# A change to a kernel

A Trainium2 kernel in raw Bass. Each change is traced through the code before it is run; then its result is given, and at the end why.

## The inputs

From the reference program:

~~~python
kernel_name = 'mk_gnn_resnorm_d4_gnn_r8_b8fc40'
~~~

The reference program's inputs, by name, type and shape:

~~~text
x: float32 [12500, 64]
src: int32 [200000]
dst: int32 [200000]
edge_attr_32: float32 [200000, 32]
edge_attr_64: float32 [200000, 64]
edge_attr_64_n2: float32 [200000, 64]
edge_attr_64_n3: float32 [200000, 64]
L0_gnn_Wq: float32 [64, 64]
L0_gnn_bq: float32 [64]
L0_gnn_Wk: float32 [64, 64]
L0_gnn_bk: float32 [64]
L0_gnn_Wv: float32 [64, 64]
L0_gnn_bv: float32 [64]
L0_gnn_Ws: float32 [64, 64]
L0_gnn_bs: float32 [64]
L0_gnn_Wg: float32 [192, 1]
L0_gnn_bg: float32 [1]
L0_gnn_ln_g: float32 [64]
L0_gnn_ln_b: float32 [64]
L0_gnn_prelu_a: float32 []
L1_gnn_W: float32 [64, 128]
L1_gnn_attn_l: float32 [2, 64]
L1_gnn_attn_r: float32 [2, 64]
L1_gnn_bn_gamma: float32 [64]
L1_gnn_bn_beta: float32 [64]
L2_gnn_W_msg: float32 [128, 64]
L2_gnn_W_q: float32 [128, 64]
L2_gnn_W_k: float32 [128, 64]
L2_gnn_W_out: float32 [64, 64]
L2_gnn_gamma: float32 [64]
L2_gnn_beta: float32 [64]
L3_gnn_msg_w1: float32 [2, 96, 64]
L3_gnn_msg_b1: float32 [2, 64]
L3_gnn_msg_w2: float32 [2, 64, 64]
L3_gnn_msg_b2: float32 [2, 64]
L3_gnn_upd_w1: float32 [128, 64]
L3_gnn_upd_b1: float32 [64]
L3_gnn_upd_w2: float32 [64, 64]
L3_gnn_upd_b2: float32 [64]
~~~

## The kernel

This version passes the check below. Parts that the changes do not touch are left out, as marked.

~~~python
from contextlib import ExitStack
import numpy as np
import concourse.bass as bass
from concourse import mybir
F32 = mybir.dt.float32
I32 = mybir.dt.int32
U32 = mybir.dt.uint32
ALU = mybir.AluOpType
ACT = mybir.ActivationFunctionType
AX = mybir.AxisListType
P = 128
J = 28
G = 7
QUAD = 4
FD = 64
HEADS = 8
FAR = -1.0e30
SKIPPED = 1.0e9
# ... lines 19 to 22 left out
def hold(e, sem, value, passed):
    e.wait_ge(sem, value)
    e.sem_inc(passed, 1)
def rows_of(i, b, size):
    return bass.ds(i * (2 * size) + b * size, size)
def bcast(ap, axis, n):
    a = ap.unsqueeze(axis)
    shape = list(a.shape)
    shape[axis] = n
    return a.to_broadcast(shape)
# ... lines 33 to 35 left out
        self.n_nodes = n_nodes
        self.edges_pp = ins["src"].shape[1]
        self.nodes_pp = ins["x"].shape[0] // P
# ... lines 39 to 41 left out
        self.groups = self.nodes_pp // G
# ... lines 43 to 47 left out
        self.qv_table = dram("qv_table", [n, 2 * FD])
        self.k_table = dram("k_table", [n, FD])
        self.k_edges = dram("k_edges", [e, FD])
# ... lines 51 to 60 left out
        self.aux = keep("aux_now", [P, self.nodes_pp, FD])
        self.same = keep("same", [P, self.edges_pp])
        self.pen = keep("pen", [P, self.edges_pp])
        self.node = keep("node_number", [P, self.nodes_pp])
        self.end_index = keep("end_index", [P, self.nodes_pp + 2 * G], U32)
        self.start_ix = keep("start_ix", [P, self.nodes_pp], U32)
        self.first_src = keep("first_src", [P, 2 * J], U32)
        self.live = keep("live", [P, self.nodes_pp])
        self.real = keep("real", [P, self.nodes_pp])
        self.degree = keep("degree", [P, self.nodes_pp])
        self.x_share = keep("x_share", [P, self.nodes_pp])
        self.mean_share = keep("mean_share", [P, self.nodes_pp])
        self.bias_share = keep("bias_share", [P, self.nodes_pp])
# ... lines 74 to 76 left out
        self.ident = keep("ident", [P, P])
# ... lines 78 to 82 left out
        self.first_index = keep("first_index", [P, 1], U32)
# ... lines 84 to 92 left out
        self.w_nodes = keep("w_nodes", [FD + 1, 4 * FD])
# ... lines 94 to 113 left out
def after(e, sem, n):
    if n > 0:
        e.wait_ge(sem, n)
def in_turn(groups, *stages, per=1):
    for step in range(per * (groups - 1) + max(lag for lag, _ in stages) + 1):
        for lag, stage in reversed(stages):
            g, off = divmod(step - lag, per)
            if off == 0 and 0 <= g < groups:
                stage(g)
def setup_phase(p, sems):
    nc, ins = p.nc, p.ins
    Q, T = p.find_rows // P, p.nodes_pp
    with ExitStack() as ctx:
        sb = lambda n, s, d=F32: ctx.enter_context(nc.sbuf_tensor(n, s, d))
        sem = lambda n: sems.enter_context(nc.semaphore(n))
# ... lines 129 to 139 left out
        row_ps = ctx.enter_context(nc.psum_tensor("row_ps", [P, T], F32))
# ... lines 141 to 143 left out
        def load(e, to, of):
            e.dma_start(to, of).then_inc(p.loaded, 16)
            p.loads += 16
        @block.sync
        def _(e):
# ... lines 149 to 152 left out
            for k, name in enumerate("qvks"):
                e.dma_start(p.w_nodes[0:FD, k * FD:(k + 1) * FD], ins[f"L0_gnn_W{name}"]).then_inc(p.x_in, 16)
                e.dma_start(p.w_nodes[FD:FD + 1, k * FD:(k + 1) * FD], ins[f"L0_gnn_b{name}"].unsqueeze(0))\
                    .then_inc(p.x_in, 16)
# ... lines 157 to 166 left out
        def _(e):
            e.dma_start(p.x[:, :, :], ins["x"].rearrange("(p t) f -> p t f", p=P)).then_inc(p.x_in, 16)
# ... lines 169 to 177 left out
        def _(e):
# ... lines 179 to 188 left out
            e.iota(p.node_i[:, :], pattern=[[1, T]], base=0, channel_multiplier=T).then_inc(before_in, 1)
# ... lines 190 to 223 left out
        def _(e):
            e.wait_ge(before_in, 2)
            for c in range(Q):
                e.wait_ge(cut, c + 1)
                e.matmul(row_ps[:, :], is_before[:, c, :], p.ones[:, 0:T], start=c == 0, stop=False)
                last = e.matmul(row_ps[:, :], is_holder[:, c, :], at_most[:, c, :], start=False,
                                stop=c == Q - 1)
            last.then_inc(added, 1)
def search_phase(p, sems):
    nc, ins = p.nc, p.ins
    W, T, groups = p.find_cols, p.nodes_pp, p.groups
    rounds = groups // 2
    half = (groups // 2 + 1) * G
    with ExitStack() as ctx:
        sb = lambda n, s, d=F32: ctx.enter_context(nc.sbuf_tensor(n, s, d))
        sem = lambda n: sems.enter_context(nc.semaphore(n))
# ... lines 240 to 243 left out
        shift = sb("shift", [P, P])
        ring = 4
        picked = sb("picked", [P, ring * G, W], I32)
        compared = sb("compared", [P, G, W])
        count = sb("found_count", [P, T])
        ends = sb("ends", [P, T])
        starts = sb("starts", [P, T])
        start_f = sb("start_f", [P, T])
        end_of_any = sb("end_of_any", [P, T])
        fix_f = sb("fix_f", [P, 1])
# ... lines 254 to 275 stand in the diff
        block = ctx.enter_context(nc.Block())
        @block.sync
        def _(e):
            def late(to, of):
                e.dma_start(to, of).then_inc(p.late, 16)
# ... lines 281 to 305 left out
            e.wait_ge(s_end, 1)
            e.dma_start(p.end_table.rearrange("(p t) a -> p (t a)", p=P), ends[:, :]).then_inc(s_endst, 16)
# ... lines 308 to 310 left out
        def _(e):
            for t in range(T):
                if t % G == 0:
                    after(e, s_counted, t // G - ring + 1)
                e.indirect_dma_start(picked[:, t % (ring * G), :], None, ins["dst_table"],
                                     bass.IndirectOffsetOnAxis(ap=p.row_u[:, t:t + 1], axis=0))\
# ... lines 317 to 329 stand in the diff
                    e.wait_ge(p.k_cleared, 16 * p.chunks)
                if t == half:
                    e.wait_ge(s_endst, 16)
                    e.indirect_dma_start(fix_f[:, :], None, p.end_table,
                                         bass.IndirectOffsetOnAxis(ap=p.first_index[:, 0:1], axis=0))\
                        .then_inc(s_fix, 16)
                    e.wait_ge(s_index, 2)
                if t == 0:
# ... lines 338 to 349 stand in the diff
                e.memset(tile[FD:FD + 1, :, :], 1.0)
            e.drain().then_inc(s_ones, 1)
            e.memset(dst_f[:, 0:1], -1.0)
# ... lines 353 to 364 stand in the diff
            e.drain()
            e.tensor_scalar(p.pen[:, :], p.same[:, :], -1.0, -FAR, ALU.add, ALU.mult)
            wg = p.param["L0_gnn_Wg"]
            e.tensor_tensor(p.gate_a[:, :], wg[:, 0:FD], wg[:, 2 * FD:3 * FD], ALU.add)
            e.tensor_tensor(p.gate_b[:, :], wg[:, FD:2 * FD], wg[:, 2 * FD:3 * FD], ALU.subtract)
# ... lines 370 to 379 left out
            e.tensor_copy(p.chain_t[:, :], ps_a[:, 3, :])
            e.tensor_copy(p.attn_l[:, :, :], ps_b[:, 0:2, 0:FD])
            e.tensor_copy(p.attn_r[:, :], ps_b[0:FD, 2, 0:2])
            e.memset(p.eps[:, 0:1], 1e-5)
# ... lines 384 to 444 stand in the diff
                e.drain()
                e.tensor_reduce(p.skip_gate[:, g:g + 2 * G], gated, AX.X, ALU.add)
                e.drain()
            e.tensor_copy(fix_lim[:, :], p.lim_i[:, :])
            e.tensor_reduce(chained[:, :], p.chain[:, :], AX.X, ALU.max)
            e.wait_ge(s_fix, 16)
            e.drain()
            e.tensor_tensor(fix_ok[:, :], fix_f[:, :], fix_lim[:, :], ALU.is_le)
# ... lines 453 to 459 left out
            e.tensor_scalar(fix_ok[:, :], fix_ok[:, :], -1.0, -SKIPPED, ALU.add, ALU.mult)
            e.drain()
            e.tensor_tensor(fix_f[:, :], fix_lim[:, :], fix_ok[:, :], ALU.add)
            e.drain()
# ... lines 464 to 469 stand in the diff
                ins_ = e.transpose(ps_a[0:FD, 1 + h, 0:FD], p.w1[:, h * FD:(h + 1) * FD],
                                   p.ident[0:FD, 0:FD])
            ins_.then_inc(from_pe, 1)
            e.wait_ge(to_pe, 2)
            e.transpose(ps_a[:, 3, :], p.chain[:, :], p.ident[:, :])
            for k in range(2):
                e.matmul(ps_b[:, k, 0:FD], att_wide[:, k, :], w1_t[:, k, :], start=True, stop=True)
            for k in range(2):
# ... lines 478 to 505 stand in the diff
                out = qv_out[g % outs]
                after(e, s_outst[g % outs], 32 * (g // outs))
                for k, part in enumerate(halves):
# ... lines 509 to 516 stand in the diff
                e.dma_start(p.qv_table.rearrange("(p t) f -> p t f", p=P)[:, now, :], out[:, :, :])\
                    .then_inc(s_outst[g % outs], 16)
# ... lines 519 to 525 stand in the diff
    def __init__(self, p, layer, ctx, gather_from, gather_into, parts=1, gathered=None):
        nc = p.nc
        self.p, self.k = p, layer
        self.heads, self.depth = p.shape[layer]
        self.width = p.width[layer]
        self.rounds = p.chunks // 2
        self.gather_from, self.gather_into = gather_from, gather_into
        tag = f"edge{layer}"
        self.sb = lambda n, s, d=F32: ctx.enter_context(nc.sbuf_tensor(f"{tag}_{n}", s, d))
        self.ps = lambda n, s: ctx.enter_context(nc.psum_tensor(f"{tag}_{n}", s, F32))
        self.sem = lambda n: ctx.enter_context(nc.semaphore(f"{tag}_{n}"))
# ... lines 537 to 544 left out
        self.begun = gathered is not None
        self.gathered = [[gathered[b]] if self.begun else [self.sem(f"gathered{b}_{c}") for c in range(parts)]
# ... lines 547 to 571 left out
    def sync(self, e, attrs):
# ... lines 573 to 576 left out
        def load(b, now):
            for tiles, of in attrs:
                e.dma_start(tiles[b], of[:, now, :]).then_inc(self.attr_in[b], 16)
        def store(b, now):
            e.dma_start(out[:, now, :], self.sums[b][:, :, :]).then_inc(self.stored[b], 16)
        for b in (0, 1):
            e.sem_inc(self.stored[b], 1)
            load(b, slice(b * J, (b + 1) * J))
        with e.Fori(0, self.rounds - 1) as i:
            for b in (0, 1):
                for c in range(self.parts):
                    self.wait_part(e, i, b, c)
                load_index(b, bass.ds(i * (2 * J) + (2 + b) * J, J))
                hold(e, self.attr_free[b], at(i, 1, 1), self.passed)
                load(b, bass.ds(i * (2 * J) + (2 + b) * J, J))
                hold(e, self.ready[b], at(i, 1, 1), self.passed)
                store(b, rows_of(i, b, J))
        for b in (0, 1):
            e.wait_ge(self.ready[b], self.rounds)
            store(b, slice((2 * self.rounds - 2 + b) * J, (2 * self.rounds - 1 + b) * J))
        for b in (0, 1):
            e.wait_ge(self.stored[b], 16 * self.rounds + 1)
# ... lines 599 to 611 stand in the diff
    def wait_part(self, e, i, b, c):
        columns = J // self.parts
        e.wait_ge(self.gathered[b][c], at(i, 16 * columns, 16 * columns))
    def wait_gathered(self, e, i, b):
        self.wait_part(e, i, b, 0)
# ... lines 617 to 624 left out
    def clear_carries(self, e):
        for b in (0, 1):
            e.sem_inc(self.val_free[b], 1)
# ... lines 628 to 638 left out
    def running_softmax(self, e, i, b):
# ... lines 640 to 647 left out
        e.tensor_tensor(self.decay_arg[:, :, :], self.lag, peak[:, :, 1:], ALU.subtract).then_inc(self.to_exp, 1)
    def exponentials(self, e, i, b, decay):
        e.wait_ge(self.to_exp, at(i, 2, 1 + b))
        rows = decay.shape[2]
        e.activation(self.weight, self.weight_arg[:, :, :], ACT.Exp).then_inc(self.weighed, 1)
        e.activation(self.weights(b), self.weight_arg[:, :, :], ACT.Exp)
        for n in range(self.heads):
            last = e.activation(decay[:, n, :, 1:], bcast(self.decay_arg[:, n, :], 1, rows), ACT.Exp)
        last.then_inc(self.decayed, 1)
# ... lines 657 to 661 left out
        now = self.val[b][:, first:first + n, :].rearrange("p f j -> p (f j)")
        return e.tensor_tensor_scan(out=now, data0=keep[:, 0:n, :].rearrange("p f j -> p (f j)"), data1=now,
                                    initial=0.0, op0=ALU.mult, op1=ALU.add)
    def lay_out(self, e, i, b):
# ... lines 666 to 670 left out
        e.activation(self.sums[b][:, :, 0:n], self.val[b][:, :, 1:].rearrange("p f j -> p j f"), ACT.Copy)\
# ... lines 672 to 677 left out
def edge_phase_0(p):
    nc = p.nc
    rows = 17
    with ExitStack() as ctx:
        tiles = p.qv_tiles
        ph = EdgePhase(p, 0, ctx, p.qv_table, lambda b, j: tiles[b][:, j, :], gathered=p.qv_gathered)
        k_in = [ph.sb(f"k{b}", [P, J, FD]) for b in (0, 1)]
        k_rows = ph.sb("k_rows", [P, FD, J + 1])
        k_ps = ph.ps("k_ps", [P, 1024])[:, 0:32 * (J + 1)].rearrange("p (f j) -> p f j", f=32)
        mask = ph.ps("mask", [P, 512])[:, 0:16 * (J + 1)].rearrange("p (f j) -> p f j", f=16)
        decay = ph.ps("decay", [P, 4, 512])[:, :, 0:rows * (J + 1)].rearrange("p h (f j) -> p h f j", f=rows)
# ... lines 689 to 698 stand in the diff
            ph.gpsimd(e)
        @block.vector
        def _(e):
            e.memset(k_rows[:, :, 0], 0.0)
            e.memset(mask[:, :, 0], 0.0)
# ... lines 704 to 706 left out
            with e.Fori(0, ph.rounds) as i:
                for b in (0, 1):
                    q = tiles[b][:, :, 0:FD].rearrange("p j f -> p f j")
                    e.wait_ge(k_turned, at(i, 2, 1 + b))
                    for half in (0, 1):
                        for part in (0, 1):
                            first = 32 * half + 16 * part
                            e.tensor_tensor_scan(
                                out=k_ps[:, 16 * part:16 * part + 16, :].rearrange("p f j -> p (f j)"),
# ... lines 716 to 765 left out
def edge_phase_1(p):
    nc = p.nc
    rows = 17
    with nc.reset_on_exit(), ExitStack() as ctx:
        g = [ctx.enter_context(nc.sbuf_tensor(f"g{b}", [P, J, FD], F32)) for b in (0, 1)]
        ph = EdgePhase(p, 1, ctx, p.x_tables[0], lambda b, j: g[b][:, j, :])
# ... lines 772 to 791 left out
        def _(e):
# ... lines 793 to 795 left out
            e.sem_inc(bond_used, 1)
# ... lines 797 to 835 left out
        def _(e):
            def lay_bond(i, b, k):
                ph.wait_attrs(e, i if k < 2 else i + 1, b, 1)
                e.wait_ge(bond_used, at(i, 2, k + 1))
                e.activation(bond_ps[:, :, :], bond[b][:, :, :], ACT.Copy).then_inc(bonded, 1)
# ... lines 841 to 853 left out
def edge_phase_2(p):
    nc = p.nc
    quads = J // QUAD
    per = 2 * quads
    rows = 13
    with nc.reset_on_exit(), ExitStack() as ctx:
        se = [ctx.enter_context(nc.sbuf_tensor(f"se{b}", [P, J, P], F32)) for b in (0, 1)]
        ph = EdgePhase(p, 2, ctx, p.x_tables[1], lambda b, j: se[b][:, j, 0:FD], quads)
# ... lines 862 to 871 left out
        qo_ps = ctx.enter_context(nc.psum_tensor("qo_ps", [P, 2, P], F32))
        ps = lambda n: ctx.enter_context(nc.psum_tensor(n, [P, QUAD, P], F32))
# ... lines 874 to 892 left out
        def _(e):
            e.sem_inc(multiplied, 2)
            def turn(i, b, c):
                n = b * quads + c
                u = n % 2
                ph.wait_part(e, i, b, c)
                e.wait_ge(moved, at(i, per, n + 1))
                for j in range(QUAD):
                    e.transpose(se_ps[u][:, j, :], se[b][:, QUAD * c + j, :], p.ident[:, :])
                for s, tile in enumerate((qr, qe)):
                    for half in range(2):
                        j = QUAD * c + 2 * half
                        last = e.transpose(q_ps[u][:, 2 * s + half, :],
                                           tile[b][:, j:j + 2, :].rearrange("p a f -> p (a f)"), p.ident[:, :])
                last.then_inc(turned, 1)
                if c == quads - 1:
                    e.drain().then_inc(ph.rows_free[b], 1)
                    e.drain().then_inc(ph.attr_free[b], 1)
            def multiply(i, b, c):
                n = b * quads + c
                u = n % 2
                e.wait_ge(moved, at(i, per, n + 3))
                e.wait_ge(taken, at(i, per, n + 2))
                e.wait_ge(scored, at(i, per, n + 1))
                for j in range(QUAD):
                    e.matmul(mk_ps[u][:, j, :], se_t[u][:, j, :], p.w2_mk[:, :], start=True, stop=True)
                for half in range(2):
                    e.matmul(qo_ps[:, half, :], q_t[u][:, half, :], p.w2_qr[:, :], start=True, stop=False)
                    last = e.matmul(qo_ps[:, half, :], q_t[u][:, 2 + half, :], p.w2_qe[:, :],
                                    start=False, stop=True)
                last.then_inc(multiplied, 1)
# ... lines 924 to 933 left out
        def _(e):
            e.sem_inc(moved, 2)
            e.sem_inc(taken, 2)
            def move(i, b, c):
                n = b * quads + c
                u = n % 2
                e.wait_ge(turned, at(i, per, n + 1))
                e.wait_ge(multiplied, at(i, per, n + 1))
                e.activation(se_t[u][:, :, :], se_ps[u][:, :, :], ACT.Copy)
                e.activation(q_t[u][:, :, :], q_ps[u][:, :, :], ACT.Copy).then_inc(moved, 1)
            def take(i, b, c):
                n = b * quads + c
                u = n % 2
                e.wait_ge(multiplied, at(i, per, n + 3))
                e.wait_ge(scored, at(i, per, n + 1))
# ... lines 949 to 952 left out
            def chunk(i, b, before):
                e.wait_ge(ph.rows_free[b], at(i, 1, 1))
                ph.wait_attrs(e, i, b, 3)
                e.activation(se[b][:, :, FD:], eh[b][:, :, :], ACT.Copy).then_inc(joined, 1)
# ... lines 957 to 973 left out
        def _(e):
            e.sem_inc(scored, 2)
# ... lines 976 to 986 left out
            e.sem_inc(msg_free, 1)
            with e.Fori(0, ph.rounds) as i:
                for b in (0, 1):
                    for c in range(quads):
                        n = b * quads + c
                        u = n % 2
                        e.wait_ge(taken, at(i, per, n + 3))
# ... lines 994 to 1011 left out
def edge_phase_3(p):
    nc = p.nc
    quads = J // QUAD
    per = 2 * quads
    K = 97
    with nc.reset_on_exit(), ExitStack() as ctx:
        comb = [ctx.enter_context(nc.sbuf_tensor(f"comb{b}", [P, J, K], F32)) for b in (0, 1)]
        ph = EdgePhase(p, 3, ctx, p.x_tables[2], lambda b, j: comb[b][:, j, 0:FD], quads)
# ... lines 1020 to 1022 left out
        ps = lambda n: ctx.enter_context(nc.psum_tensor(n, [P, QUAD, P], F32))
# ... lines 1024 to 1038 left out
        def _(e):
            e.sem_inc(multiplied, 2)
            def turn(i, b, c):
                n = b * quads + c
                ph.wait_part(e, i, b, c)
                e.wait_ge(moved, at(i, per, n + 1))
                for j in range(QUAD):
                    last = e.transpose(t_ps[n % 2][0:K, j, :], comb[b][:, QUAD * c + j, :], p.ident[:, :])
                last.then_inc(turned, 1)
                if c == quads - 1:
                    e.drain().then_inc(ph.rows_free[b], 1)
            def multiply(i, b, c):
                n = b * quads + c
                e.wait_ge(moved, at(i, per, n + 3))
                e.wait_ge(taken, at(i, per, n + 1))
                for j in range(QUAD):
                    last = e.matmul(h_ps[n % 2][:, j, :], comb_t[n % 2][:, j, :], p.w3_hidden[:, :],
                                    start=True, stop=True)
                last.then_inc(multiplied, 1)
# ... lines 1058 to 1066 left out
        def _(e):
            e.sem_inc(moved, 2)
            e.sem_inc(taken, 2)
            for b in (0, 1):
                e.activation(comb[b][:, :, K - 1:], p.ones[:, 0:J].unsqueeze(2), ACT.Copy)
            def move(i, b, c):
                n = b * quads + c
                e.wait_ge(turned, at(i, per, n + 1))
                e.wait_ge(multiplied, at(i, per, n + 1))
                e.activation(comb_t[n % 2][:, :, :], t_ps[n % 2][0:K, :, :], ACT.Copy).then_inc(moved, 1)
            def take(i, b, c):
                n = b * quads + c
                e.wait_ge(multiplied, at(i, per, n + 3))
                e.activation(ph.val[b][:, :, 1 + QUAD * c:1 + QUAD * (c + 1)],
                             h_ps[n % 2][:, :, :].rearrange("p j f -> p f j"), ACT.Relu).then_inc(taken, 1)
            def chunk(i, b, before):
                e.wait_ge(ph.rows_free[b], at(i, 1, 1))
                ph.wait_attrs(e, i, b, 1)
                e.activation(comb[b][:, :, FD:K - 1], ea[b][:, :, :], ACT.Copy).then_inc(joined, 1)
# ... lines 1086 to 1101 left out
        def _(e):
            ph.clear_carries(e)
            e.memset(mask[:, :, 0], 0.0)
            with e.Fori(0, ph.rounds) as i:
                for b in (0, 1):
# ... lines 1107 to 1109 left out
                    e.wait_ge(taken, at(i, per, (b + 1) * quads + 2))
# ... lines 1111 to 1114 left out
def fix_phase(p, layer):
# ... lines 1116 to 1118 left out
    with nc.reset_on_exit(), ExitStack() as ctx:
        sb = lambda n, s, dt=F32: ctx.enter_context(nc.sbuf_tensor(f"fix{layer}_{n}", s, dt))
        sem = lambda n: ctx.enter_context(nc.semaphore(f"fix{layer}_{n}"))
        row = sb("row", [P, w])
# ... lines 1123 to 1127 left out
        ps = ctx.enter_context(nc.psum_tensor(f"fix{layer}_ps", [P, n, P], F32))
        ps_t = ctx.enter_context(nc.psum_tensor(f"fix{layer}_ps_t", [P, n, P], F32))
        ps_s = ctx.enter_context(nc.psum_tensor(f"fix{layer}_ps_s", [P, 130], F32))
        got, ready, done, v2a, a2v = sem("got"), sem("ready"), sem("done"), sem("v2a"), sem("a2v")
# ... lines 1132 to 1175 left out
        def _(e):
            if h:
                e.wait_ge(v2p, 1)
                for k in range(h):
                    last = e.matmul(ps[:, k, :], wide[:, k, :], p.ident[:, :], start=True, stop=True)
                last.then_inc(p2v, 1)
                e.wait_ge(a2v, 1)
                for k in range(h):
                    last = e.transpose(ps_t[:, k, :], wide[:, k, :], p.ident[:, :])
                last.then_inc(p2v, 1)
                e.wait_ge(v2p, 2)
                for k in range(h):
                    s = slice(k * (d + 1), (k + 1) * (d + 1))
                    last = e.matmul(ps_s[:, s], turned[:, k, :], p.carry[:, s], start=True, stop=True)
# ... lines 1190 to 1193 left out
class NodePhase:
    def __init__(self, p, layer, ctx):
        nc = p.nc
        self.p, self.layer, self.groups = p, layer, p.groups
        T = p.nodes_pp
        tag = f"node{layer}"
        self.sb = lambda n, s, d=F32: ctx.enter_context(nc.sbuf_tensor(f"{tag}_{n}", s, d))
        self.sem = lambda n: ctx.enter_context(nc.semaphore(f"{tag}_{n}"))
        self.ps = lambda n, s: ctx.enter_context(nc.psum_tensor(f"{tag}_{n}", s, F32))
        self.rows = self.sb("rows", [P, T, p.width[layer]])
# ... lines 1204 to 1219 left out
    def shares(self, e, g, share, heads, depth):
        now = self.now(g)
        rows = self.rows[:, now, 0:heads * (depth + 1)].rearrange("p t (h d) -> p t h d", h=heads)
# ... lines 1223 to 1229 left out
        self.ph, self.square = ph, square
        sem = lambda n: ph.sem(f"{name}_{n}")
# ... lines 1232 to 1241 left out
        now = self.ph.now(g)
# ... lines 1243 to 1251 left out
    def turn_over(self, e, g, live=None):
# ... lines 1253 to 1277 left out
class Product:
    def __init__(self, ph, name, wide, cols):
        self.ph, self.wide, self.cols = ph, wide, cols
# ... lines 1281 to 1284 left out
        sem = lambda n: ph.sem(f"{name}_{n}")
        self.given, self.turned, self.moved = sem("given"), sem("turned"), sem("moved")
        self.done, self.used = sem("done"), sem("used")
    def turn(self, e, g, tile):
        e.wait_ge(self.given, g + 1)
        after(e, self.moved, g)
        for t in range(G):
            last = e.transpose(self.t_ps[0:self.wide, t // QUAD, t % QUAD, :], tile[:, t, :],
                               self.ph.p.ident[:, :])
        last.then_inc(self.turned, 1)
    def move(self, e, g, how=ACT.Copy):
        e.wait_ge(self.turned, g + 1)
        after(e, self.done, g - 1)
        to, wide = self.tile_t[g % 2], self.wide
        e.activation(to[0:wide, 0:QUAD, :], self.t_ps[0:wide, 0, :, :], how)
        e.activation(to[0:wide, QUAD:G, :], self.t_ps[0:wide, 1, 0:G - QUAD, :], how).then_inc(self.moved, 1)
    def multiply(self, e, g, w):
        e.wait_ge(self.moved, g + 1)
        after(e, self.used, g - 1)
        for t in range(G):
            last = e.matmul(self.h_ps[g % 2][:, t, :], self.tile_t[g % 2][0:w.shape[0], t, :], w[:, :],
# ... lines 1306 to 1310 left out
class PairProduct:
    def __init__(self, ph, name, banks=None):
        self.ph = ph
# ... lines 1314 to 1316 left out
        sem = lambda n: ph.sem(f"{name}_{n}")
        self.given, self.turned, self.moved = sem("given"), sem("turned"), sem("moved")
        self.done, self.used = sem("done"), sem("used")
    def clear(self, e):
        e.memset(self.t_ps[FD:P, G // 2, :], 0.0)
    def turn(self, e, g, tile):
        e.wait_ge(self.given, g + 1)
        after(e, self.moved, g)
        for k in range(G // 2):
            e.transpose(self.t_ps[:, k, :], tile[:, 2 * k:2 * k + 2, :].rearrange("p t f -> p (t f)"),
                        self.ph.p.ident[:, :])
        e.transpose(self.t_ps[0:FD, G // 2, :], tile[:, G - 1, :], self.ph.p.ident[:, :]).then_inc(self.turned, 1)
    def move(self, e, g, how=ACT.Copy, **args):
        e.wait_ge(self.turned, g + 1)
        after(e, self.done, g - 1)
        e.activation(self.tile_t[g % 2][:, :, :], self.t_ps[:, :, :], how, **args).then_inc(self.moved, 1)
    def multiply(self, e, g, w):
        e.wait_ge(self.moved, g + 1)
        after(e, self.used, g - 1)
        for k in range(QUAD):
            last = e.matmul(self.h_ps[g % 2][:, k, :], self.tile_t[g % 2][:, k, :], w[:, :], start=True, stop=True)
# ... lines 1338 to 1341 left out
def node_phase_0(p):
    nc = p.nc
    T, groups = p.nodes_pp, p.groups
    with nc.reset_on_exit(), ExitStack() as ctx:
        ph = NodePhase(p, 0, ctx)
# ... lines 1347 to 1356 left out
        s_first, s_last = ph.sem("first"), ph.sem("last")
# ... lines 1358 to 1367 left out
        def _(e):
            ph.gather(e)
            for t in range(T):
                if t % G == 0:
                    e.wait_ge(er_ready, t // G + 1)
                e.indirect_dma_start(p.er_edges, bass.IndirectOffsetOnAxis(ap=p.start_ix[:, t:t + 1], axis=0),
                                     er[:, t, :], None, bounds_check=p.n_edges - 1,
                                     oob_is_err=False).then_inc(sent, 16)
# ... lines 1376 to 1390 left out
        def _(e):
# ... lines 1392 to 1396 left out
            def take_er(g):
                e.activation(er[:, ph.now(g), :], times_attn.result(e, g), ACT.Copy).then_inc(times_attn.used, 1)
# ... lines 1399 to 1408 left out
        def _(e):
# ... lines 1410 to 1451 left out
            def finish(g):
                second.scale(e, g, p.x[:, ph.now(g), :])
                e.drain().then_inc(times_attn.given, 1)
                e.sem_inc(ph.finished, 1)
# ... lines 1456 to 1462 left out
def node_phase_1(p):
    nc = p.nc
    T, groups = p.nodes_pp, p.groups
    ring = 3
    even, odd = float((T // G) * QUAD) / T, float((T // G) * (QUAD - 1)) / T
    rows_n, nodes_n = float(p.n_rows), float(p.n_nodes)
    with nc.reset_on_exit(), ExitStack() as ctx:
        ph = NodePhase(p, 1, ctx)
# ... lines 1471 to 1486 left out
        done, kept, counted = ph.sem("done"), ph.sem("kept"), ph.sem("counted")
# ... lines 1488 to 1499 left out
        def _(e):
            def turn(g):
                e.wait_ge(given, g + 1)
                after(e, moved, g)
                for t in range(G):
                    last = e.transpose(t_ps[:, t % 2, t // 2, :], agg[g % ring][:, t, :], p.ident[:, :])
                last.then_inc(turned, 1)
            def multiply(g):
                e.wait_ge(moved, g + 1)
                after(e, kept, g - 1)
                to, of = h_ps[g % 2], tile_t[g % 2]
                e.matmul(to[:, :, :], w_pair[:, 0, :], of[:, 0, :, :], start=True, stop=False)
                e.matmul(to[:, 0:QUAD - 1, :], w_pair[:, 1, :], of[:, 1, 0:QUAD - 1, :], start=False, stop=True)\
                    .then_inc(done, 1)
            def turn_back(g):
                e.wait_ge(lit, g + 1)
                after(e, taken, g - 1)
                for k in range(QUAD):
                    last = e.matmul(back_ps[g % 2][:, k, :], held[:, g, k, :], centred[:, :], start=True, stop=True)
                last.then_inc(back, 1)
# ... lines 1520 to 1526 left out
        def _(e):
            def move(g):
                e.wait_ge(turned, g + 1)
                after(e, done, g - 1)
                to = tile_t[g % 2]
                e.activation(to[:, 0, :, :], t_ps[:, 0, :, :], ACT.Copy)
                e.activation(to[:, 1, 0:QUAD - 1, :], t_ps[:, 1, 0:QUAD - 1, :], ACT.Copy).then_inc(moved, 1)
            def keep(g):
                e.wait_ge(done, g + 1)
                e.activation(held[:, g, :, :], h_ps[g % 2][:, :, :], ACT.Copy).then_inc(kept, 1)
# ... lines 1537 to 1548 left out
        def _(e):
            halves = (slice(0, FD), slice(FD, P))
# ... lines 1551 to 1570 left out
            def count(g):
# ... lines 1572 to 1616 left out
def node_phase_2(p):
    nc = p.nc
    T, groups = p.nodes_pp, p.groups
    early = groups - 2
    with nc.reset_on_exit(), ExitStack() as ctx:
        ph = NodePhase(p, 2, ctx)
# ... lines 1623 to 1651 left out
        def _(e):
# ... lines 1653 to 1655 left out
            def finish(g):
                second.act_scale(e, g, p.x[:, ph.now(g), :]).then_inc(times_next.given, 1)
                e.sem_inc(ph.finished, 1)
# ... lines 1659 to 1714 left out
def node_phase_3(p):
    nc = p.nc
    T, groups = p.nodes_pp, p.groups
    early = groups - 2
    with nc.reset_on_exit(), ExitStack() as ctx:
        ph = NodePhase(p, 3, ctx)
# ... lines 1721 to 1739 left out
        def _(e):
# ... lines 1741 to 1743 left out
            e.transpose(times_w.t_ps[0:FD, 0, 1, :], p.msg_bias[:, :], p.ident[:, :]).then_inc(w_turned, 1)
# ... lines 1745 to 1770 left out
        def _(e):
# ... lines 1772 to 1813 left out
            in_turn(groups,
# ... lines 1815 to 1818 left out
                    (12, finish), per=2)
def gnn_program(nc, ins, out, n_nodes):
    with ExitStack() as top:
        p = Program(nc, ins, out, n_nodes, top)
# ... lines 1823 to 1828 stand in the diff
                p.dst_i = early_sb("dst_i", [P, p.edges_pp], I32)
                p.node_i = early_sb("node_i", [P, p.nodes_pp], I32)
                p.lim_i = early_sb("lim_i", [P, 1], I32)
                p.before = early_sb("before", [P, P])
                p.att_cols = early_sb("att_cols", [FD, 4])
                p.row = early_sb("found_row", [P, p.nodes_pp])
                p.row_u = early_sb("found_row_u", [P, p.nodes_pp], U32)
                early_sem = lambda n: sems.enter_context(nc.semaphore(n))
                p.dst_in, p.x_in = early_sem("dst_in"), early_sem("x_in")
                p.loaded, p.loads = early_sem("weights_loaded"), 0
                p.k_cleared = early_sem("k_cleared")
                p.late, p.lates = early_sem("late_weights"), 0
                setup_phase(p, sems)
                search_phase(p, sems)
# ... lines 1843 to 1854 left out
def laid_out(inputs, edges_pp, nodes_pp, find):
    n_nodes, n_edges = inputs["x"].shape[0], inputs["src"].shape[0]
# ... lines 1857 to 1873 left out
def kernel(**inputs):
    import concourse.bacc as bacc
    from concourse.bass_utils import run_bass_kernel_spmd
    n_nodes, n_edges = inputs["x"].shape[0], inputs["src"].shape[0]
    edges_pp = -(-n_edges // (P * 2 * J)) * 2 * J
    nodes_pp = -(-(n_nodes + 1) // (P * 2 * G)) * 2 * G
# ... lines 1880 to 1887 left out
~~~

## The check

Each version is built for the chip and then run in the instruction-level simulator with its race detector on. The run must end, and the outputs must be finite and agree with the reference within bounds. A version can fail by a data race, a semaphore race, a deadlock, NaN or inf, wrong values, a read of memory that it has not written, or a refusal by the build. The simulator fills memory that was never written with NaN and refuses most reads of bytes that still belong to an earlier tile.

## Change 1, to the kernel above

~~~diff
--- before.py
+++ after.py
@@ -254,22 +254,22 @@
         fix_lim = sb("fix_lim", [P, 1])
         fix_ok = sb("fix_ok", [P, 1])
         chained = sb("chained", [P, 1])
-        firsts = sb("k_firsts", [P, FD])
-        k_all = sb("k_all", [P, T, FD])
+        firsts, k_all = p.firsts, p.k_all
         outs = 4
         x_t = [sb(f"x_t{b}", [FD + 1, G, P]) for b in (0, 1)]
         qv_out = [sb(f"qv_out{u}", [P, G, 2 * FD]) for u in range(outs)]
         ps_a = ctx.enter_context(nc.psum_tensor("setup_ps_a", [P, 4, P], F32))
         ps_b = ctx.enter_context(nc.psum_tensor("setup_ps_b", [P, 4, P], F32))
+        node_ps = ps_b[:, 3, 1:1 + T]
         xt_ps = ctx.enter_context(nc.psum_tensor("xt_ps", [P, 2, QUAD, P], F32))
         proj_ps = ctx.enter_context(nc.psum_tensor("proj_ps", [P, 2 * QUAD, 4 * FD], F32))
         to_pe, from_pe = sem("setup_to_pe"), sem("setup_from_pe")
         s_got = [sem(f"s_got{g}") for g in range(groups)]
         s_end, s_endst, s_last, s_shifted = sem("s_end"), sem("s_endst"), sem("s_last"), sem("s_shifted")
         s_index, s_fix = sem("s_index"), sem("s_fix")
-        s_sent, s_first, s_done = sem("s_sent"), sem("s_first"), sem("s_done")
         s_ones, s_xps, s_xt = sem("s_ones"), sem("s_xps"), sem("s_xt")
         s_proj, s_taken, s_out = sem("s_proj"), sem("s_taken"), sem("s_out")
+        s_skip, s_skipped = sem("s_skip"), sem("s_skipped")
         s_outst = [sem(f"s_outst{u}") for u in range(outs)]
         halves = [slice(0, QUAD), slice(QUAD, G)]
         er_cleared, s_counted = sem("er_cleared"), sem("s_counted")
@@ -317,13 +317,13 @@
                     .then_inc(s_got[t // G], 16)
             for u in range(outs):
                 e.wait_ge(s_outst[u], 32 * (1 + (groups - 1 - u) // outs))
-            for b in (0, 1):
-                for j in range(J):
-                    e.indirect_dma_start(p.qv_tiles[b][:, j, :], None, p.qv_table,
-                                         bass.IndirectOffsetOnAxis(ap=p.first_src[:, b * J + j:b * J + j + 1], axis=0))\
-                        .then_inc(p.qv_gathered[b], 16)
+            e.wait_ge(p.loaded, p.loads)
+            for n in range(p.begun):
+                e.indirect_dma_start(p.qv_tiles[n // J][:, n % J, :], None, p.qv_table,
+                                     bass.IndirectOffsetOnAxis(ap=p.first_src[:, n:n + 1], axis=0))\
+                    .then_inc(p.qv_gathered[n // J], 16)
             e.indirect_dma_start(firsts[:, :], None, p.k_table,
-                                 bass.IndirectOffsetOnAxis(ap=p.first_index[:, 0:1], axis=0)).then_inc(s_first, 16)
+                                 bass.IndirectOffsetOnAxis(ap=p.first_index[:, 0:1], axis=0)).then_inc(p.k_first, 16)
             for t in [*range(1, T), 0]:
                 if t == 1:
                     e.wait_ge(s_index, 1)
@@ -338,12 +338,7 @@
                     e.wait_ge(s_index, 3)
                 e.indirect_dma_start(p.k_edges, bass.IndirectOffsetOnAxis(ap=p.start_ix[:, t:t + 1], axis=0),
                                      k_all[:, t, :], None, bounds_check=p.n_edges - 1,
-                                     oob_is_err=False).then_inc(s_sent, 16)
-            e.wait_ge(s_first, 16)
-            e.wait_ge(s_sent, 16 * T)
-            e.dma_start(p.k_edges.rearrange("(p j) f -> p j f", p=P)[:, 0, :], firsts[:, :])\
-                .then_inc(s_done, 16)
-            e.wait_ge(s_done, 16)
+                                     oob_is_err=False).then_inc(p.k_sent, 16)
         @block.vector
         def _(e):
             for tile in x_t:
@@ -353,12 +348,67 @@
             e.wait_ge(p.dst_in, 16)
             e.tensor_copy(dst_f[:, 1:], p.dst_i[:, :])
             e.tensor_copy(p.node[:, :], p.node_i[:, :])
+            e.tensor_copy(node_ps[:, :], p.node_i[:, :])
             e.memset(shift[:, 0:1], 0.0)
             e.tensor_copy(shift[:, 1:P], p.ident[:, 0:P - 1])
             e.drain()
             e.tensor_copy(p.first[:, :], dst_f[:, 1:2])
             e.tensor_copy(p.first_index[:, :], p.dst_i[:, 0:1])
             e.tensor_copy(tail_wide[:, :], dst_f[:, p.edges_pp:].to_broadcast([P, P]))
+            def ends_of(g):
+                now = slice(g * G, (g + 1) * G)
+                e.wait_ge(s_got[g], 16 * G)
+                of = slice(g % ring * G, (g % ring + 1) * G)
+                e.tensor_tensor(compared[:, :, :], picked[:, of, :], bcast(node_ps[:, now], 2, W), ALU.is_le)
+                e.drain().then_inc(s_counted, 1)
+                e.tensor_reduce(count[:, now], compared[:, :, :], AX.X, ALU.add)
+                e.drain()
+            def indices(now):
+                e.tensor_tensor(end_of_any[:, now], ends[:, now], starts[:, now], ALU.is_gt)
+                e.drain()
+                e.tensor_scalar(start_f[:, now], end_of_any[:, now], -1.0, -SKIPPED, ALU.add, ALU.mult)
+                e.tensor_tensor(count[:, now], starts[:, now], end_of_any[:, now], ALU.mult)
+                e.drain()
+                e.tensor_tensor(start_f[:, now], start_f[:, now], count[:, now], ALU.add)
+                e.drain()
+                e.tensor_copy(p.start_ix[:, now], start_f[:, now])
+                e.drain().then_inc(s_index, 1)
+            for g in range(half // G):
+                ends_of(g)
+            e.scalar_tensor_tensor(ends[:, 0:half], p.row[:, 0:half], float(W), count[:, 0:half], ALU.mult, ALU.add)
+            e.drain()
+            e.tensor_copy(starts[:, 1:half], ends[:, 0:half - 1])
+            e.drain()
+            indices(slice(1, half))
+            for g in range(half // G, groups):
+                ends_of(g)
+            e.scalar_tensor_tensor(ends[:, half:], p.row[:, half:], float(W), count[:, half:], ALU.mult, ALU.add)
+            e.drain().then_inc(s_end, 1)
+            e.sem_inc(s_last, 1)
+            e.tensor_copy(starts[:, half:], ends[:, half - 1:T - 1])
+            e.wait_ge(s_shifted, 1)
+            e.tensor_copy(starts[:, 0:1], ps_b[:, 3, 0:1])
+            e.drain()
+            indices(slice(half, T))
+            indices(slice(0, 1))
+            e.tensor_scalar(p.real[:, :], p.node[:, :], float(p.n_nodes), None, ALU.is_lt)
+            e.tensor_tensor(p.degree[:, :], ends[:, :], starts[:, :], ALU.subtract)
+            e.drain()
+            e.tensor_tensor(p.degree[:, :], p.degree[:, :], p.real[:, :], ALU.mult)
+            e.tensor_scalar(count[:, :], ends[:, :], -1.0, 0.0, ALU.add, ALU.max)
+            e.drain()
+            e.tensor_scalar(p.live[:, :], p.degree[:, :], 0.0, None, ALU.is_gt)
+            e.tensor_copy(p.end_index[:, 0:T], count[:, :])
+            e.memset(p.end_index[:, T:], 0)
+            e.drain()
+            e.tensor_scalar(p.x_share[:, :], p.live[:, :], -1.0, 2.0, ALU.mult, ALU.add)
+            e.tensor_scalar(p.mean_share[:, :], p.degree[:, :], 1e-8, None, ALU.add)
+            e.drain()
+            e.reciprocal(p.mean_share[:, :], p.mean_share[:, :])
+            e.drain()
+            e.tensor_tensor(p.bias_share[:, :], p.mean_share[:, :], p.degree[:, :], ALU.mult)
+            e.drain()
+            e.tensor_tensor(p.mean_share[:, :], p.mean_share[:, :], p.live[:, :], ALU.mult)
             e.wait_ge(p.loaded, p.loads)
             e.tensor_copy(att_wide[:, :, :], bcast(p.att_cols[:, 0:2], 2, P)).then_inc(to_pe, 1)
             e.tensor_tensor(p.same[:, :], dst_f[:, 1:], dst_f[:, 0:p.edges_pp], ALU.is_equal)
@@ -384,61 +434,7 @@
             e.memset(p.eps[:, 1:2], 1e-6)
             b2 = p.param["L3_gnn_msg_b2"]
             e.tensor_tensor(p.msg_bias[:, :], b2[:, 0:FD], b2[:, FD:], ALU.add)
-            def ends_of(g):
-                now = slice(g * G, (g + 1) * G)
-                e.wait_ge(s_got[g], 16 * G)
-                of = slice(g % ring * G, (g % ring + 1) * G)
-                e.tensor_tensor(compared[:, :, :], picked[:, of, :], bcast(p.node[:, now], 2, W), ALU.is_le)
-                e.drain().then_inc(s_counted, 1)
-                e.tensor_reduce(count[:, now], compared[:, :, :], AX.X, ALU.add)
-                e.drain()
-            def indices(now):
-                e.tensor_tensor(end_of_any[:, now], ends[:, now], starts[:, now], ALU.is_gt)
-                e.drain()
-                e.tensor_scalar(start_f[:, now], end_of_any[:, now], -1.0, -SKIPPED, ALU.add, ALU.mult)
-                e.tensor_tensor(count[:, now], starts[:, now], end_of_any[:, now], ALU.mult)
-                e.drain()
-                e.tensor_tensor(start_f[:, now], start_f[:, now], count[:, now], ALU.add)
-                e.drain()
-                e.tensor_copy(p.start_ix[:, now], start_f[:, now])
-                e.drain().then_inc(s_index, 1)
-            for g in range(half // G):
-                ends_of(g)
-            e.scalar_tensor_tensor(ends[:, 0:half], p.row[:, 0:half], float(W), count[:, 0:half], ALU.mult, ALU.add)
-            e.drain()
-            e.tensor_copy(starts[:, 1:half], ends[:, 0:half - 1])
-            e.drain()
-            indices(slice(1, half))
-            for g in range(half // G, groups):
-                ends_of(g)
-            e.scalar_tensor_tensor(ends[:, half:], p.row[:, half:], float(W), count[:, half:], ALU.mult, ALU.add)
-            e.drain().then_inc(s_end, 1)
-            e.sem_inc(s_last, 1)
-            e.tensor_copy(starts[:, half:], ends[:, half - 1:T - 1])
-            e.wait_ge(s_shifted, 1)
-            e.tensor_copy(starts[:, 0:1], ps_b[:, 3, 0:1])
-            e.drain()
-            indices(slice(half, T))
-            indices(slice(0, 1))
-            e.tensor_scalar(p.real[:, :], p.node[:, :], float(p.n_nodes), None, ALU.is_lt)
-            e.tensor_tensor(p.degree[:, :], ends[:, :], starts[:, :], ALU.subtract)
-            e.drain()
-            e.tensor_tensor(p.degree[:, :], p.degree[:, :], p.real[:, :], ALU.mult)
-            e.tensor_scalar(count[:, :], ends[:, :], -1.0, 0.0, ALU.add, ALU.max)
-            e.drain()
-            e.tensor_scalar(p.live[:, :], p.degree[:, :], 0.0, None, ALU.is_gt)
-            e.tensor_copy(p.end_index[:, 0:T], count[:, :])
-            e.memset(p.end_index[:, T:], 0)
-            e.drain()
-            e.tensor_scalar(p.x_share[:, :], p.live[:, :], -1.0, 2.0, ALU.mult, ALU.add)
-            e.tensor_scalar(p.mean_share[:, :], p.degree[:, :], 1e-8, None, ALU.add)
-            e.drain()
-            e.reciprocal(p.mean_share[:, :], p.mean_share[:, :])
-            e.drain()
-            e.tensor_tensor(p.bias_share[:, :], p.mean_share[:, :], p.degree[:, :], ALU.mult)
-            e.drain()
-            e.tensor_tensor(p.mean_share[:, :], p.mean_share[:, :], p.live[:, :], ALU.mult)
-            e.wait_ge(s_taken, 2 * groups)
+            e.wait_ge(s_skipped, groups)
             for g in range(0, T, 2 * G):
                 gated = compared.rearrange("p t w -> p (t w)")[:, 0:2 * G * FD].rearrange("p (t f) -> p t f", f=FD)
                 e.tensor_tensor(gated, p.aux[:, g:g + 2 * G, :], bcast(p.gate_a[:, :], 1, 2 * G), ALU.mult)
@@ -464,6 +460,33 @@
             e.tensor_copy(p.fix_to[:, :], fix_f[:, :])
         @block.tensor
         def _(e):
+            e.wait_ge(p.x_in, 16 * 9)
+            e.wait_ge(s_ones, 1)
+            def turn(g):
+                after(e, s_xt, g)
+                for t in range(G):
+                    last = e.transpose(xt_ps[0:FD, t // QUAD, t % QUAD, :], p.x[:, g % groups * G + t, :], p.ident[:, :])
+                last.then_inc(s_xps, 1)
+            def project(g):
+                e.wait_ge(s_xt, g + 1)
+                for k, part in enumerate(halves):
+                    after(e, s_taken, 2 * g - 1 + k)
+                    for t in range(part.start, part.stop):
+                        last = e.matmul(proj_ps[:, t, 0:3 * FD], x_t[g % 2][:, t, :], p.w_nodes[:, 0:3 * FD],
+                                        start=True, stop=True)
+                    last.then_inc(s_proj, 1)
+            def project_skip(g):
+                e.wait_ge(s_xt, groups + g + 1)
+                after(e, s_skipped, g)
+                for t in range(G):
+                    last = e.matmul(proj_ps[:, t, 3 * FD:], x_t[g % 2][:, t, :], p.w_nodes[:, 3 * FD:],
+                                    start=True, stop=True)
+                last.then_inc(s_skip, 1)
+            in_turn(groups, (0, turn), (2, project), per=2)
+            e.wait_ge(s_last, 1)
+            e.matmul(ps_b[:, 3, 0:1], shift[:, :], ends[:, T - 1:T], start=True, stop=True).then_inc(s_shifted, 1)
+            e.wait_ge(s_taken, 2 * groups)
+            in_turn(groups, (0, lambda g: turn(groups + g)), (2, project_skip), per=2)
             e.wait_ge(to_pe, 1)
             e.matmul(ps_a[:, 0, :], tail_wide[:, :], p.ident[:, :], start=True, stop=True)
             for h in range(2):
@@ -478,28 +501,12 @@
                 ins_ = e.matmul(ps_b[0:FD, 2, k:k + 1], w1_t[:, k, :], p.att_cols[:, 2 + k:3 + k],
                                 start=True, stop=True)
             ins_.then_inc(from_pe, 1)
-            e.wait_ge(p.x_in, 16 * 9)
-            e.wait_ge(s_ones, 1)
-            def turn(g):
-                after(e, s_xt, g)
-                for t in range(G):
-                    last = e.transpose(xt_ps[0:FD, t // QUAD, t % QUAD, :], p.x[:, g * G + t, :], p.ident[:, :])
-                last.then_inc(s_xps, 1)
-            def project(g):
-                e.wait_ge(s_xt, g + 1)
-                for k, part in enumerate(halves):
-                    after(e, s_taken, 2 * g - 1 + k)
-                    for t in range(part.start, part.stop):
-                        last = e.matmul(proj_ps[:, t, :], x_t[g % 2][:, t, :], p.w_nodes[:, :], start=True, stop=True)
-                    last.then_inc(s_proj, 1)
-            in_turn(groups, (0, turn), (2, project), per=2)
-            e.wait_ge(s_last, 1)
-            e.matmul(ps_b[:, 3, 0:1], shift[:, :], ends[:, T - 1:T], start=True, stop=True).then_inc(s_shifted, 1)
         @block.scalar
         def _(e):
             def move(g):
                 e.wait_ge(s_xps, g + 1)
-                after(e, s_proj, 2 * (g - 1))
+                after(e, s_proj, min(2 * (g - 1), 2 * groups))
+                after(e, s_skip, g - 1 - groups)
                 e.activation(x_t[g % 2][0:FD, 0:QUAD, :], xt_ps[0:FD, 0, :, :], ACT.Copy)
                 e.activation(x_t[g % 2][0:FD, QUAD:G, :], xt_ps[0:FD, 1, 0:G - QUAD, :], ACT.Copy).then_inc(s_xt, 1)
             def take(g):
@@ -509,8 +516,7 @@
                     rows = slice(g * G + part.start, g * G + part.stop)
                     e.wait_ge(s_proj, 2 * g + k + 1)
                     e.activation(out[:, part, :], proj_ps[:, part, 0:2 * FD], ACT.Copy)
-                    e.activation(k_all[:, rows, :], proj_ps[:, part, 2 * FD:3 * FD], ACT.Copy)
-                    e.activation(p.aux[:, rows, :], proj_ps[:, part, 3 * FD:], ACT.Copy).then_inc(s_taken, 1)
+                    e.activation(k_all[:, rows, :], proj_ps[:, part, 2 * FD:3 * FD], ACT.Copy).then_inc(s_taken, 1)
                 e.drain().then_inc(s_out, 1)
                 e.wait_ge(s_out, g + 1)
                 now = slice(g * G, (g + 1) * G)
@@ -519,7 +525,11 @@
                 e.dma_start(p.k_table.rearrange("(p t) f -> p t f", p=P)[:, now, :], k_all[:, now, :])\
                     .then_inc(s_outst[g % outs], 16)
             e.wait_ge(s_ones, 1)
+            def take_skip(g):
+                e.wait_ge(s_skip, g + 1)
+                e.activation(p.aux[:, g * G:(g + 1) * G, :], proj_ps[:, 0:G, 3 * FD:], ACT.Copy).then_inc(s_skipped, 1)
             in_turn(groups, (1, move), (3, take), per=2)
+            in_turn(groups, (1, lambda g: move(groups + g)), (3, take_skip), per=2)
             for u in range(outs):
                 e.wait_ge(s_outst[u], 32 * (1 + (groups - 1 - u) // outs))
 class EdgePhase:
@@ -599,13 +609,16 @@
     def gpsimd(self, e):
         for b in (0, 1):
             e.sem_inc(self.rows_free[b], 1)
-        for i in range(1 if self.begun else 0, self.rounds):
+        done = self.p.begun if self.begun else 0
+        for i in range(self.rounds):
             for b in (0, 1):
                 now = self.index[b][:, :] if i else self.p.first_src[:, b * J:(b + 1) * J]
                 if i:
                     e.wait_ge(self.index_in[b], 16 * i)
                     e.wait_ge(self.rows_free[b], i + 1)
                 for j in range(J):
+                    if 2 * J * i + J * b + j < done:
+                        continue
                     e.indirect_dma_start(self.gather_into(b, j), None, self.gather_from,
                                          bass.IndirectOffsetOnAxis(ap=now[:, j:j + 1], axis=0))\
                         .then_inc(self.gathered[b][j * self.parts // J], 16)
@@ -689,10 +702,15 @@
         product = ph.sb("product", [P, FD, J])
         score = ph.sb("score", [P, 4, J])
         k_turned, k_used = ph.sem("k_turned"), ph.sem("k_used")
+        first_in = ph.sem("first_in")
         block = ctx.enter_context(nc.Block())
         k_edges = p.k_edges.rearrange("(p j) f -> p j f", p=P)
         @block.sync
         def _(e):
+            e.wait_ge(p.k_first, 16)
+            e.wait_ge(p.k_sent, 16 * p.nodes_pp)
+            e.dma_start(k_edges[:, 0, :], p.firsts[:, :]).then_inc(first_in, 16)
+            e.wait_ge(first_in, 16)
             ph.sync(e, [([t[:, :, :] for t in k_in], k_edges)])
         @block.gpsimd
         def _(e):
@@ -1823,6 +1841,10 @@
         with nc.reset_on_exit(), ExitStack() as sems:
             p.qv_tiles = [sems.enter_context(nc.sbuf_tensor(f"qv{b}", [P, J, 2 * FD], F32)) for b in (0, 1)]
             p.qv_gathered = [sems.enter_context(nc.semaphore(f"qv_gathered{b}")) for b in (0, 1)]
+            p.k_all = sems.enter_context(nc.sbuf_tensor("k_all", [P, p.nodes_pp, FD], F32))
+            p.firsts = sems.enter_context(nc.sbuf_tensor("k_firsts", [P, FD], F32))
+            p.k_sent, p.k_first = (sems.enter_context(nc.semaphore(n)) for n in ("k_sent", "k_first"))
+            p.begun = J + J // 2
             with ExitStack() as early:
                 early_sb = lambda n, s, d=F32: early.enter_context(nc.sbuf_tensor(n, s, d))
                 p.zeros = early_sb("zeros", [P, J * FD])
~~~

### Trace

1. Diff in order.
 - Allocations: `firsts, k_all = p.firsts, p.k_all`; `node_ps = ps_b[:, 3, 1:1 + T]` in PSUM; `s_sent, s_first, s_done` go; `s_skip, s_skipped` come.
 - gpsimd: a wait on `p.loaded`; 42 qv gathers instead of 56; `p.k_first` and `p.k_sent` replace the local semaphores; the final waits and the `firsts` store go.
 - vector: the node copy into `node_ps`; the `ends_of`/`indices` part moves ahead of the weight work; the gating waits on `s_skipped`.
 - tensor: projection comes first with columns 0:192, then the shift matmul, then a second turn and `project_skip` on columns 192:256, then the weight work.
 - scalar: `move` has new waits; `take` drops aux; `take_skip` is added.
 - `EdgePhase.gpsimd` skips by `done`; `edge_phase_0` sync stores `firsts`; `gnn_program` allocates the shared items.

2. Is `node_ps` legal? `ps_b` is [P,4,128] fp32, 2048 bytes, one bank. The view starts at column 385, 4-byte aligned, and is fp32. `compared` takes `picked` from SBUF and `node_ps` from PSUM, so one PSUM input, which is the limit the Trainium skill gives in its PSUM page. The view needs T at most 127. T's value is not printed. PSUM total: ps_a 1 bank, ps_b 1, xt_ps 4096 bytes is 2, proj_ps 8*256*4 = 8192 is 4, so 8 banks, the same as before.

3. Who writes and reads `node_ps`? `e.tensor_copy(node_ps[:, :], p.node_i[:, :])` precedes an `e.drain()`, and every `ends_of` comes later. `p.node_i` comes from the setup iota in an earlier block. On tensor, the first write to that bank is now `ps_b[:, 3, 0:1]` behind `e.wait_ge(s_last, 1)`. Vector raises `s_last` after the drain of `s_end`, past all reads of `node_ps`. Between `s_last` and `s_shifted` vector only does the `starts[:, half:]` copy, SBUF to SBUF. No bank overlap there.

4. Could the later weight matmuls into `ps_b[:, k, 0:FD]` meet vector's read of `ps_b[:, 3, 0:1]`? They follow `e.wait_ge(to_pe, 2)`; vector raises `to_pe` only after that read and many drains. The clearing of bits by `start=True` leaves data, and `node_ps` is no longer read by then.

5. Does moved vector code lose the `p.loaded` guard it needed? It reads `p.row`, `picked`, `node_ps`, `ends`, `p.node`: none printed as loaded through `load`. `shift` already read `p.ident` before the `p.loaded` wait, so tensor's earlier use of `ident` does not need that wait either. `p.x_in` 16*9 covers four W, four b and x: 9 transfers. Row FD of `x_t` is covered by `s_ones`.

6. Projection trips. Tensor order: turn0, project0, turn1, project1. Scalar order: move0, take0, move1, take1. project(0) needs s_xt 1 from move0; take0 needs s_proj 1 and 2; turn1 needs s_xt 1; move1 needs s_xps 2. No cycle. Half k of group g waits s_taken 2g-1+k, exactly the take of that half in g-1.

7. Second pass. turn(groups) waits s_xt = groups, the end of the last move. move(groups) waits s_proj 2(groups-1), which is project(groups-2) done, the last user of that slot. move(groups+1): min gives 2*groups, project(groups-1) done. move(groups+2): s_skip >= 1, so project_skip(0) is done. A middle trip groups+5 waits s_skip 4, project_skip(3), same parity. Last, groups+groups-1, waits groups-2. All right.

8. Does `x_t[g % 2]` in `project_skip` match the slot `move(groups + g)` wrote? That needs groups even. `nodes_pp` is built as a multiple of 2*G, so groups is even. The source index `g % groups * G + t` wraps properly.

9. proj_ps sharing: `project_skip` starts after `e.wait_ge(s_taken, 2 * groups)`, so scalar no longer reads these banks. project_skip(g) waits s_skipped g; take_skip(g) waits s_skip g+1. `proj_ps[:, 0:G, 3*FD:]` reads seven written blocks, never t=7. Single matmuls with start and stop do not accumulate, so neighbours sharing a bank keep their data.

10. Cross-engine cycle? Tensor waits s_last from vector; vector waits s_got from gpsimd; gpsimd's gathers wait s_counted only, and afterwards s_outst from scalar's first loop, which needs nothing from vector beyond s_ones. Vector's s_shifted wait is served by tensor once its first loop is over. Tensor's skip loop needs scalar only, then to_pe, which vector raises before it waits on s_skipped. Gpsimd waits s_index 1, 2, 3, raised in order by `indices`. Sync's left-out lines before `s_end` cannot be judged.

11. `compared` as `gated`: vector alone uses it, long after the last reduce and several drains. `p.aux` has all groups written once s_skipped reaches groups. The old s_taken wait is no longer needed there.

12. The wait for the k scatter is carried over the block end: sources `k_all`, `firsts` and offsets `start_ix`, `first_index` live beyond the early scope. Before scatter, s_outst totals cover both stores of every take, so `k_all` and the tables are landed. In `edge_phase_0`, sync waits k_first 16 and k_sent 16*T, a full count, stores `firsts`, waits `first_in`, then loads k rows. Only sync touches `k_edges` there. The full total avoids the partial-count hazard the Trainium skill describes for DMAs sharing a semaphore.

13. Gathers: begun = 28+14 = 42. Search issues n=0..27 into tile 0, 28..41 into tile 1 with offset column n. In the edge phase i=0, b=0 skips all; b=1, j=0..13 give 28..41 < 42, skipped; j=14 gives 42, issued with `first_src[:, 28 + 14]`. Semaphore per buffer: 28*16 = 448, what `wait_part` asks. At i=1 the number is at least 56 and all go, behind index_in 16 and rows_free 2. Other layers have `self.begun` False, done 0, the old loop. The remaining gathers write persistent tiles that readers guard by `gathered`.

14. Can a search buffer be freed with a DMA in flight? `picked` by s_got, `fix_f` by s_fix, `qv_out` by scalar's last s_outst waits, `ends` by s_endst. The dropped gpsimd waits concerned only `k_all`, `firsts` and `k_edges`, handled in step 12.

15. Space: `k_all` is T*256 bytes, now also held in setup and edge phase 0. Those totals cannot be formed from the printed lines.

16. Weighing: no ordering fault found. The riskiest new access is `node_ps` in the bank the shift matmul writes, closed by the drain carrying `s_end` before `s_last`; next the scatter whose wait is carried over, covered by `e.wait_ge(p.k_sent, 16 * p.nodes_pp)`. Remaining risk is space and unseen lines. The forecast is a pass.

Verdict before the run: it passes the check (chance of passing: 83 in 100).

### Result

The version passed the check. It also gave the right result on a Trainium2 chip.

## Why change 1 passed

A near version failed with a data race:

~~~text
RaceCondition: Single-core race (core 0)
READ(first_src) without proper synchronization with prior op WRITE(first_src) that updates weights_loaded to 128, but this READ only waited on weights_loaded >= 112. The prior op is SDMA packets on HWDGE queue of SP (qSPDynamicHW) engines 0,1,2,3,4,5,6,7,8,9,10,11,12,13,14,15 (#10 on engine 0).
Prior Instruction I-62 :  SP DMACopy out=[dt.uint32@first_src_set:[[56, 128], [1, 56]]] in=[dt.uint32@in_src_set:[[1568, 128], [1, 56]]] queue=qSPDynamicHW mode=Copy oob_is_err=True cce_op=AluOpType.bypass single_packet=False ant_dge_precooked=True  update:S[weights_loaded]+=16
[cut]
~~~

From that version to this one:

~~~diff
--- before.py
+++ after.py
@@ -318,4 +318,5 @@
             for u in range(outs):
                 e.wait_ge(s_outst[u], 32 * (1 + (groups - 1 - u) // outs))
+            e.wait_ge(p.loaded, p.loads)
             for n in range(p.begun):
                 e.indirect_dma_start(p.qv_tiles[n // J][:, n % J, :], None, p.qv_table,
~~~

The change could most easily have broken at the `p.qv_tiles` gathers, which take their offsets from `p.first_src`. A load on SP that counts on `p.loaded` fills that tile.

In the kernel before, gpsimd had no `p.loaded` wait there. Order came through a chain. Vector waited `p.loaded` and then raised `to_pe`. Tensor waited `to_pe` before it projected, scalar stored the results, and gpsimd waited those stores on `s_outst`. The change puts tensor's projection ahead of `e.wait_ge(to_pe, 1)`, so `s_outst` no longer implies that the weight loads are done. The new `e.wait_ge(p.loaded, p.loads)` before the loop replaces the chain.

The near version lacks exactly that line. Its message names `WRITE(first_src)`, which updates `weights_loaded` to 128, and a read that had waited only for 112, one load of 16 short. The part of the message shown does not name the reading instruction; it is likely the first of these gathers. Where the 112 comes from is not printed.

The rule is in the DMA page, and the message shows the case: once a DMA's full completion count has arrived, its data has landed, so order a reader behind that count.

The trace in hindsight. The forecast was right, but no step closed the risk that decided the case. Step 1 lists "a wait on `p.loaded`". Step 13 checks the offset columns, yet never asks who writes `first_src` or what orders that load. Step 10 lists gpsimd's waits and omits `p.loaded`. Step 16 ranks `node_ps` as "The riskiest new access"; the near run failed at a `first_src` read, which this version guards by `e.wait_ge(p.loaded, p.loads)`.

Step 5 rests on a guess: that vector reads `p.ident` early does not order tensor's read, and the writer is left out. The pass settles that doubt for the simulator, as well as T in step 2 and space in step 15. The recounted numbers of steps 6, 7 and 13 hold.

To carry over. When work is moved ahead of a semaphore wait on one engine, list the loads whose completion other engines learned only through that wait, including DMA offset tables such as `first_src`, and find a full-count wait for each.
